# A change to a kernel

A Trainium2 kernel in raw Bass. Each change is traced through the code before it is run; then its result is given, and at the end why.

## The inputs

From the reference program:

~~~python
kernel_name = 'mk_audio_tower_d2_tok_aud1d256_r4_42f6e2'
~~~

The reference program's inputs, by name, type and shape:

~~~text
x: float32 [16, 4096]
L0_attn_Q: float32 [8, 32, 64]
L0_attn_K: float32 [8, 32, 64]
L0_attn_VO: float32 [8, 64, 64]
L0_ffn_gate_w: float32 [64, 16]
L0_ffn_gate_b: float32 [16]
L0_ffn_w1: float32 [16, 64, 128]
L0_ffn_b1: float32 [16, 128]
L0_ffn_w2: float32 [16, 128, 64]
L0_ffn_b2: float32 [16, 64]
L0_ffn_gamma: float32 [64]
L0_ffn_beta: float32 [64]
L1_attn_Wqk: float32 [128, 64]
L1_attn_Wv: float32 [64, 64]
L1_attn_Wpos: float32 [8, 3]
L1_attn_bpos: float32 [8]
L1_attn_Wproj: float32 [64, 64]
L1_attn_bproj: float32 [64]
L1_attn_gating: float32 [8]
L1_ffn_router_w: float32 [8, 64]
L1_ffn_w1: float32 [8, 64, 64]
L1_ffn_b1: float32 [8, 64]
L1_ffn_w2: float32 [8, 64, 64]
L1_ffn_b2: float32 [8, 64]
~~~

## The kernel

This version passes the check below. Parts that the changes do not touch are left out, as marked.

~~~python
from contextlib import ExitStack
import numpy as np
import concourse.bass as bass
from concourse import mybir
ALU = mybir.AluOpType
ACT = mybir.ActivationFunctionType
AX = mybir.AxisListType
F32 = mybir.dt.float32
F32R = mybir.dt.float32r
BF16 = mybir.dt.bfloat16
U32 = mybir.dt.uint32
P = 128
# ... lines 13 to 20 left out
D = WIN
WALL = 16 * P + 4 * P
Q0, K0, V0 = 0, 256, 512
# ... lines 24 to 27 left out
NT = 2 * B
H = 8
PAIRS = H // 2
UNITS = B * PAIRS
CH = 8
TC = NT // CH
EPS = 1e-5
# ... lines 35 to 39 left out
def bc(ap, shape):
    return ap.broadcast_to(shape)
# ... lines 42 to 44 left out
    def __init__(self, eng, sem):
        self.eng, self.sem, self.n, self.base = eng, sem, 0, 0
# ... lines 47 to 58 left out
def tower(nc, x, taps, consts, w_raw, gate_b0, w1_01, b1_0, w2_0, b2_0, gamma,
          split_sel, wpos, wproj, bproj, b1_1, w2_1, b2_1, out):
    with ExitStack() as ctx:
        def sb(name, shape, dt=F32):
            return ctx.enter_context(nc.sbuf_tensor(name, shape, dt))
        ps = ctx.enter_context(nc.psum_tensor("ps", [P, 8, 512], F32))
        res = sb("res", [P, NT, D])
        vall = sb("vall", [P, 2, H, B, D // H])
        cols_area = sb("cols_area", [P, B + 1, 2 * P])
        xab = cols_area[:].rearrange("p b q -> p (b q)").bitcast(BF16).rearrange("p (k b q) -> p k b q", k=2, b=B + 1)
        columns = [xab[:, k, 0:B].rearrange("p b q -> p (b q)").rearrange("p (c q) -> p c q", c=CH) for k in range(2)]
        cst = sb("cst", [P, consts.shape[1]])
        ident_b = sb("ident_b", [P, P], BF16)
        fold = sb("fold", [P, D])
        small = sb("small", [P, 5 + H])
        rowsc = sb("rowsc", [P, 3, NT])
        w64 = sb("w64", [P, 3, W64], BF16)
# ... lines 76 to 80 left out
        bprojb = sb("bprojb", [P, D])
        gb = sb("gb", [P, 2, D])
        posw = sb("posw", [P, 5, H])
        gbs = sb("gbs", [P, 16])
        b1s = [sb("b1s0", [P, 16]), sb("b1s1", [P, 4])]
        w2s = [sb("w2s0", [P, 16, D]), sb("w2s1", [P, 4, D])]
        wall = sb("wall", [P, WALL])
        wst = [wall[:, 0:16 * P], wall[:, 16 * P:WALL]]
        gates = sb("gates", [P, 24])
        b2s = sb("b2s", [P, 8])
        b2p = sb("b2p", [3 * 32, D], BF16)
        selb = sb("selb", [3 * 8, 4, P], BF16)
        big = sb("big", [P, 8 * 2048])
        mid = sb("mid", [P, 6 * 1024])
        pos_t = sb("pos_t", [P, H, 2, 256])
        tail = sb("tail", [P, 2 * 256 + 64 + 2 * 512])
        x2 = big[:, 11264:15360].rearrange("p (t a d) -> p t a d", t=NT, a=2)
        column_rest = [tail[:, 576:1088], tail[:, 1088:1600], big[:, 15360:15872], big[:, 15872:16384]]
# ... lines 99 to 102 left out
        o_sel1 = o_dist + 2 * 256
# ... lines 104 to 110 left out
        def sem(name):
            held.append(nc.alloc_semaphore(name))
            return held[-1]
        def phase(program):
            program()
            nc.clear_and_free_semaphores(held)
            held.clear()
            nc.all_engine_barrier()
        def chain(eng, name):
            return Chain(eng, sem(name))
        def tokens():
# ... lines 122 to 146 left out
            with nc.Block() as block:
# ... lines 148 to 178 left out
                    def squares(g):
                        act.wait_ge(s_ft, g + 1)
                        nc.scalar.activation(power[:, g // 2, 8 * (g % 2):8 * (g % 2) + 8],
                                             ps[:, 4 + g].rearrange("p (b k) -> p b k", b=8), ACT.Square).then_inc(s_pw, 1)
# ... lines 183 to 212 left out
                def _(dve):
# ... lines 214 to 263 left out
                    rows = res[:].rearrange("p (b t) d -> p t b d", t=2)
# ... lines 265 to 269 left out
                def _(pool):
                    link = chain(pool, "tok_pool")
                    nc.gpsimd.memset(wps[:], 0.0).then_inc(s_wz, 1)
                    link(nc.gpsimd.memset(xab[:, :, B], 0.0))
                    pool.wait_ge(s_cst, 16)
                    link(nc.gpsimd.tensor_copy(ident_b[:], ident))
                    link(nc.gpsimd.tensor_tensor(fold[:], ident[:, 0:D], ident[:, D:P], ALU.add))
                    pool.wait_ge(s_md, 1)
                    link(nc.gpsimd.tensor_tensor(lo[0:D], raw_rest[0:D], md[0:D], ALU.subtract))
                @block.tensor
                def _(pe):
                    def turn(g):
                        for n, m in enumerate((3, 2, 0)):
                            pe.wait_ge(s_prod, 3 * g + n + 1)
                            for c in range(4):
                                pair = product[g % 2][m].rearrange("p b j -> p (b j)")[:, P * c:P * c + P]
                                last = nc.tensor.matmul(ps[:, g, P * c:P * c + P], pair, ident, start=(n == 0 and c == 0), stop=(n == 2 and c == 3))
                        last.then_inc(s_z, 1)
# ... lines 288 to 294 left out
                    for g in range(GROUPS + 1):
                        if g < GROUPS:
                            turn(g)
# ... lines 298 to 448 stand in the diff
                self.parts = work[:, 0:6 * n].rearrange("p (t s) -> p t s", t=n)
                self.both = work[:, 6 * n:8 * n].rearrange("p (t s) -> p t s", t=n)
                self.var, self.rs, self.nh = (work[:, 8 * n + k * n:9 * n + k * n] for k in range(3))
                self.step = work[:, 11 * n:11 * n + 1]
                self.shift, self.minus = work[:, 12 * n:13 * n], work[:, 13 * n:14 * n]
                self.s_half_way = sem(tag + "_norm_shift")
                self.s_var, self.s_rs, self.s_nh = sem(tag + "_norm_var"), sem(tag + "_norm_rsd"), sem(tag + "_minus_half")
# ... lines 456 to 462 left out
            def variance(self):
# ... lines 464 to 467 left out
                nc.vector.tensor_scalar(self.var, self.both[:, :, 1], EPS, None, ALU.add).then_inc(self.s_var, 1)
            def root(self, pool, i):
                pool.wait_ge(self.s_var, i + 1)
                nc.gpsimd.tensor_tensor(self.rs, self.var, self.nh, ALU.pow).then_inc(self.s_rs, 1)
            def root_and_shift(self, pool, i):
                pool.wait_ge(self.s_var, i + 1)
                nc.gpsimd.tensor_tensor(self.rs, self.var, self.nh, ALU.pow).then_inc(self.s_half_way, 1)
                pool.wait_ge(self.s_half_way, 2 * i + 1)
                nc.gpsimd.tensor_tensor(self.shift, self.both[:, :, 0], self.rs, ALU.mult).then_inc(self.s_half_way, 1)
                pool.wait_ge(self.s_half_way, 2 * i + 2)
                nc.gpsimd.tensor_tensor(self.shift, self.minus, self.shift, ALU.subtract).then_inc(self.s_rs, 1)
            def normed(self, out_, tiles, t):
                return nc.vector.tensor_scalar(out_, tiles, self.both[:, t, 0:1], self.rs[:, t:t + 1], ALU.subtract, ALU.mult)
# ... lines 481 to 485 left out
        gamma_beta = bass.AP(tensor=gamma.tensor, offset=0, ap=[[0, P], [D, 2], [1, D]])
        pos_in = bass.AP(tensor=wpos.tensor, offset=0, ap=[[0, P], [H, 5], [1, H]])
        bproj = bass.AP(tensor=bproj.tensor, offset=0, ap=[[0, P], [1, D]])
# ... lines 489 to 491 left out
        def attention0_and_experts0(block, later):
            scale = D ** -0.5
            QUADS = 2
# ... lines 495 to 505 left out
            xs = [take_a(256).bitcast(BF16).rearrange("p (k q) -> p k q", k=2) for _ in range(2)]
# ... lines 507 to 513 left out
            M = ps[:, 7]
            OT = ps[:, 7, 0:2 * D].rearrange("p (t d) -> p t d", t=2)
            s_xs, s_pr, s_out = (sem("L0_" + n) for n in ("xs_ready", "projected", "projection_in_sbuf"))
            s_S, s_mx, s_E, s_inv, s_A, s_AT, s_at = (sem("L0_" + n) for n in (
                "scores", "minus_max", "exps", "inverse_sums", "probabilities", "probabilities_turned", "turned_in_sbuf"))
            s_PV, s_O, s_OT, s_add = (sem("L0_" + n) for n in ("outputs", "outputs_in_sbuf", "outputs_turned", "added"))
            s_pad, s_nx, s_scaled = sem("L0_padded"), sem("L0_next_normed"), sem("L0_next_scaled")
            link = chain(nc.vector, "L0_dve")
# ... lines 522 to 527 stand in the diff
                par, g = at(k)
                return (KN, 1 - par) if g == 0 else (V1N, 1 - par)
# ... lines 530 to 532 left out
            E = 16
            DUOS = E // 2
            RING = 4
# ... lines 536 to 543 left out
            xc = [tile(9344), tile(9856)]
# ... lines 545 to 558 left out
            s_xf, s_tr, s_xc = (sem("e0_" + n) for n in ("x_fetched", "x_turned", "x_columns"))
# ... lines 560 to 571 left out
            def _(pe):
# ... lines 573 to 624 left out
                def duos(c, q):
                    known = isinstance(c, int)
                    for e in range(DUOS):
# ... lines 628 to 630 left out
                        elif not known or c < CH - 1:
                            pe.wait_ge(s_xc, c + 2)
# ... lines 633 to 640 left out
                        if e == TURN_SUM and (not known or c >= 1):
# ... lines 642 to 660 stand in the diff
                    for tq in range(2):
                        for i in range(4):
                            r = slice(32 * i, 32 * i + 32)
                            last = nc.tensor.matmul(S[:, i, tq], q32[par][r, g, P * tq:P * tq + P], k32[par][r, g], start=True, stop=True)
                    last.then_inc(s_S, 1)
                def turn(r, R):
                    pe.wait_ge(s_A, R + 1)
                    for j in range(2):
                        if not isinstance(R, int) or R >= 1:
                            pe.wait_ge(s_at, 2 * R - 1 + j)
                        for c in range(2):
                            for tq in range(2):
                                last = nc.tensor.transpose(AT[:, j, c, P * tq:P * tq + P], e_sb[r % 4][:, j, tq, P * c:P * c + P], ident)
                        last.then_inc(s_AT, 1)
# ... lines 675 to 689 left out
                def slot(j, k, more=True, route=None):
                    N = 2 * QUADS * j + k
# ... lines 692 to 694 left out
                    if more or k < 2 * QUADS - 1:
                        pe.wait_ge(s_E, 2 * N + 2)
                        if g == 1:
                            pe.wait_ge(s_out, 2 * N + 4)
# ... lines 699 to 706 stand in the diff
                        pe.wait_ge(s_out, 2 * N + (2 if not more and par == 1 else 6))
                        outputs_turn(1 - par)
                    if not known or N >= 1:
                        outputs(2 * k - 1, 2 * N - 1)
                    if route:
# ... lines 712 to 718 stand in the diff
                    turn(2 * k + 1, 2 * N + 1)
                    if g == 0:
# ... lines 721 to 734 stand in the diff
                with pe.Fori(1, B // 2 - 1) as j:
# ... lines 736 to 739 left out
                for c in range(2):
                    pe.wait_ge(s_nx, 2 * c + 2)
                    pe.wait_ge(s_E, 4 * B - 1)
                    for k in range(TC):
                        last = nc.tensor.transpose(ps[:, c, P * k:P * k + P], x2[:, TC * c + k].rearrange("p a d -> p (a d)"), ident)
# ... lines 745 to 750 stand in the diff
                outputs_turn((B - 1) % 2)
# ... lines 752 to 764 left out
            def _(act):
                def columns_out(c, q):
                    act.wait_ge(s_tr, c + 1)
                    if not isinstance(c, int) or c >= 2:
                        act.wait_ge(s_h, DUOS * (c - 1))
                    nc.scalar.activation(xc[q], X if not isinstance(c, int) or c >= 2 else ps[:, c], ACT.Copy).then_inc(s_xc, 1)
                def gap(c):
                    act.wait_ge(s_dv, c + 1)
                    nc.scalar.activation(wts[:, 0], wts[:, 0], ACT.Exp).then_inc(s_ex, 1)
# ... lines 774 to 782 left out
                def next_scale(c, tiles):
                    act.wait_ge(e0_norm.s_rs, c + 1)
                    for t in tiles:
                        one = slice(TC * c + t, TC * c + t + 1)
                        nc.scalar.activation(x2[:, one], bc(res[:, one].unsqueeze(2), [P, 1, 2, D]), ACT.Identity,
                                             scale=e0_norm.rs[:, t:t + 1], bias=e0_norm.shift[:, t:t + 1]).then_inc(s_e0_nx, 1)
# ... lines 789 to 815 left out
                            weights(c + 1, 1 - q)
# ... lines 817 to 823 stand in the diff
                def exps(r, R):
                    act.wait_ge(s_mx, R + 1)
                    if not isinstance(R, int) or R >= 4:
                        act.wait_ge(s_AT, 2 * (R - 3))
                    for jj in range(2):
                        for tq in range(2):
                            last = nc.scalar.activation(e_sb[r % 4][:, jj, tq, 0:NW], S[:, 2 * (r % 2) + jj, tq, 0:NW], ACT.Exp, scale=-1.0,
                                                        bias=minus[r % 4][:, jj, tq:tq + 1], accum_out=total[r % 4][:, jj, tq:tq + 1])
                    last.then_inc(s_E, 1)
                def o_out(b, par):
# ... lines 834 to 836 left out
                    nc.scalar.activation(o_sb[par], O[:, par], ACT.Copy).then_inc(s_O, 1)
                def slot(j, k, more=True, then=None):
                    N = 2 * QUADS * j + k
# ... lines 840 to 842 left out
                    if (not known or N >= 1) and (more or (par, g) in ((0, 0), (0, 1))):
# ... lines 844 to 847 left out
                        project_out(*second_of(k - 1), FIRST + 2 * N - 1)
                    if more or par == 0:
                        if g == 0 and (not known or b >= 1):
                            act.wait_ge(s_S, 2 * b)
# ... lines 852 to 873 stand in the diff
                    for k in range(2 * QUADS):
                        slot(j, k)
                for k in range(2 * QUADS):
                    slot(B // 2 - 1, k, False, (lambda: columns_first()) if k == 2 * QUADS - 2 else None)
# ... lines 878 to 884 stand in the diff
                    duos(c, c % 2)
                later.next_scale, later.own_scale = next_scale, own_scale
            @block.vector
            def _(dve):
                def best(c):
                    dve.wait_ge(s_lg, c + 1)
                    nc.vector.tensor_tensor(lg, ROUTE(c, 2)[:, 0:TC * E].rearrange("p (t e) -> p t e", t=TC), bc(gbs[:].unsqueeze(1), [P, TC, E]), ALU.add).then_inc(s_lc, 1)
# ... lines 892 to 895 left out
                    nc.vector.tensor_tensor(wts[:, 0], v8[:, :, 1], v8[:, :, 0], ALU.subtract).then_inc(s_dv, 1)
# ... lines 897 to 983 left out
                def maxima(r):
                    a = r % 2
                    nc.vector.tensor_reduce(minus[r % 4], S[:, 2 * a:2 * a + 2, :, 0:NW], AX.X, ALU.min).then_inc(s_mx, 1)
                def inverses(r, R):
                    dve.wait_ge(s_E, R + 1)
                    if not isinstance(R, int) or R >= 4:
                        dve.wait_ge(s_A, R - 3)
                    nc.vector.reciprocal(inverse[r % 4], total[r % 4]).then_inc(s_inv, 1)
# ... lines 992 to 1001 left out
                def slot(j, k, more=True, route=None):
                    N = 2 * QUADS * j + k
# ... lines 1004 to 1007 left out
                    if unit:
# ... lines 1009 to 1014 stand in the diff
                    copy(2 * k, 2 * N)
                    if unit:
                        inverses(2 * k + 2, 2 * N + 2)
# ... lines 1018 to 1022 left out
                    if route:
                        route()
# ... lines 1025 to 1038 stand in the diff
                for k in range(2 * QUADS - 1):
                    slot(B // 2 - 1, k, False)
# ... lines 1041 to 1046 left out
                add(B - 1)
                dve.wait_ge(s_add, B)
# ... lines 1049 to 1054 stand in the diff
                later.finish, later.next_norm = finish, next_norm
            @block.gpsimd
            def _(pool):
                def fetch_chunk(c):
                    pool.wait_ge(s_tr, c)
                    nc.gpsimd.tensor_copy(xf, x2[:, span(TC * c, TC)].rearrange("p t a d -> p (t a d)")).then_inc(s_xf, 1)
# ... lines 1061 to 1073 left out
                def duos(c):
# ... lines 1075 to 1081 left out
                    for h in ((0, 1), (2,), (3,), (4,), (5,), (6,), (7,), ())[c]:
                        pos_scores(h)
# ... lines 1084 to 1092 stand in the diff
                def normalise(b):
                    norm.root(pool, b)
                    pool.wait_ge(norm.s_rs, b + 1)
                    for n in range(2):
                        t = 2 * b + n
                        last = nc.gpsimd.tensor_scalar(x2[:, t], bc(res[:, t].unsqueeze(1), [P, 2, D]), norm.both[:, n, 0:1], norm.rs[:, n:n + 1],
                                                       ALU.subtract, ALU.mult)
                    last.then_inc(s_scaled, 1)
# ... lines 1101 to 1114 stand in the diff
                            fetch(b + 2, b % 2)
# ... lines 1116 to 1134 left out
            def _(sp):
                def spread(c, q):
                    known = isinstance(c, int)
                    sp.wait_ge(s_ct, c + 1)
                    there = spread_w[span(c, 1)].rearrange("o e q -> (o e) q")
                    sp.dma_start(there, ct[q][0:E]).then_inc(s_cd, 16)
                    sp.wait_ge(s_cd, 16 * (c + 1))
                    for e in range(DUOS):
                        s = DUOS * c + e
                        if not known or s >= RING:
# ... lines 1145 to 1150 stand in the diff
                spread(1, 1)
                with sp.Fori(1, CH // 2) as j:
                    spread(2 * j, 0)
                    spread(2 * j + 1, 1)
                sp.wait_ge(s_sel, 16)
                for n in range(RING):
                    sp.wait_ge(s_cb[n], 32 * (DUOS // RING * CH))
# ... lines 1158 to 1164 left out
        def attention1_and_experts1(block, e0):
            scale = (D // H) ** -0.5
            QUADS = 2
# ... lines 1168 to 1179 left out
            xs = [take(256).bitcast(BF16).rearrange("p (k q) -> p k q", k=2) for _ in range(2)]
            o_sb = [take(512).rearrange("p (g q) -> p g q", g=QUADS) for _ in range(2)]
            rest = [take(256) for _ in range(2)]
# ... lines 1183 to 1185 left out
            RING = 8
# ... lines 1187 to 1197 left out
            Y = ps[:, 6, 384:512].rearrange("p (t d) -> p t d", t=2)
# ... lines 1199 to 1201 left out
            s_xs, s_qkp, s_hi, s_rest, s_md, s_parts = (sem("L1_" + n) for n in ("xs_ready", "qk_projected", "qk_hi", "qk_rest", "qk_mid", "parts_ready"))
            s_st, s_q, s_k = (sem("L1_" + n) for n in ("stacked", "q_in_sbuf", "k_in_sbuf"))
            s_S, s_max, s_mhl, s_mtp, s_qm = (sem("L1_" + n) for n in ("scores", "max", "max_parts", "max_turned", "q_with_max"))
            s_T, s_E, s_v, s_PV, s_O = (sem("L1_" + n) for n in ("turned_scores", "exps", "values_padded", "outputs", "outputs_in_sbuf"))
# ... lines 1206 to 1211 left out
            posT = pos_t
            pvT = [tail[:, 256 * n:256 * n + 256] for n in range(2)]
# ... lines 1214 to 1220 stand in the diff
            PART = 3 * E
            half = NT // 2
            c3 = mid[:, 3072:3072 + NT * 48].bitcast(BF16).rearrange("p (t r s) -> p t r s", t=NT, r=3)
# ... lines 1224 to 1236 left out
            s_tr, s_xc, s_lg, s_lc, s_dv, s_ex = (sem("e1_" + n) for n in ("x_turned", "x_columns", "logits", "logits_out", "gap", "gap_exp"))
            s_c3, s_ctp, s_ct, s_pad3 = (sem("e1_" + n) for n in ("weight_parts", "weights_turned", "weights_ready", "weight_parts_zeroed"))
            s_h, s_hid, s_cb, s_wgt, s_w2 = (sem("e1_" + n) for n in ("hidden", "activated", "weights_spread", "weighted", "second_done"))
            s_ysb, s_yt, s_done, s_out = (sem("e1_" + n) for n in ("sum_in_sbuf", "sum_turned", "added", "stored"))
# ... lines 1241 to 1245 left out
            def _(pe):
                def project(b, par):
                    pe.wait_ge(s_xs, b + 1)
                    if not isinstance(b, int) or b >= 1:
                        pe.wait_ge(s_rest, b)
                    if not isinstance(b, int) or b >= 4:
                        pe.wait_ge(s_otr, b - 3)
                    if not isinstance(b, int) or b >= 5:
                        pe.wait_ge(s_fin, b - 4)
                    for n, kind in enumerate((0, 0, 1)):
                        last = nc.tensor.matmul(QK, w64[:, n, QK1], xs[par][:, kind], start=(n == 0), stop=(n == 2))
                    last.then_inc(s_qkp, 1)
# ... lines 1258 to 1340 left out
                def x_columns(c):
                    if c < 2:
                        pe.wait_ge(e0.s_hid, e0.duos)
                    elif c == 2:
                        pe.wait_ge(e0.s_m, e0.duos)
                    pe.wait_ge(e0.s_e0_nx, TC * c + TC)
                    cols.turn(pe, c)
# ... lines 1348 to 1573 left out
                def high(b, par):
                    act.wait_ge(s_qkp, b + 1)
                    if not isinstance(b, int) or b >= 2:
                        act.wait_ge(s_st, PAIRS * (b - 1))
                    nc.scalar.activation(parts[par][:, 0], QK, ACT.Copy).then_inc(s_hi, 1)
# ... lines 1579 to 1663 left out
                def columns_out(c):
                    act.wait_ge(s_tr, c + 1)
                    nc.scalar.activation(xcol[:, c], ps[:, X_BANK[c]], ACT.Copy).then_inc(s_xc, 1)
# ... lines 1667 to 1928 left out
                def fetch(b, par):
                    if not isinstance(b, int) or b >= 2:
                        pool.wait_ge(s_qkp, b - 1)
                    pool.wait_ge(cols.s_lo, b // 2 + 1)
                    pool.wait_ge(cols.s_h2, b // 2 + 1)
                    nc.gpsimd.tensor_copy(xs[par], xab[:, :, b]).then_inc(s_xs, 1)
# ... lines 1935 to 2012 left out
            def _(sp):
                def store(c):
                    sp.wait_ge(s_done, c + 1)
                    for tq in range(2):
                        for first, n in ((0, 112), (112, 16 - tq)):
                            src = res[first:first + n].rearrange("p (b t) d -> p b t d", t=2)
                            sp.dma_start(out[bass.ds(2 * c, 2), P * tq + first:P * tq + first + n].rearrange("b w d -> w b d"),
                                         src[:, bass.ds(2 * c, 2), tq]).then_inc(s_out, 16)
                with sp.Fori(0, CH) as c:
                    store(c)
                sp.wait_ge(s_out, 16 * 4 * CH)
        class Later:
            pass
        def experts0_to_experts1():
            later = Later()
            with nc.Block() as block:
# ... lines 2029 to 2035 stand in the diff
    n = (SIG - 1) * UP + 1
# ... lines 2037 to 2058 left out
    cols = np.where(k < NB, np.cos(ang * k), np.sin(ang * (k - NB + 1)))
# ... lines 2060 to 2088 left out
    gamma_beta = np.stack([a["L0_ffn_gamma"], a["L0_ffn_beta"]])
# ... lines 2090 to 2104 left out
        "b2_1": np.tile(np.concatenate([a["L1_ffn_b2"]] * 3 + [np.zeros((8, D), np.float32)]), (3, 1)),
# ... lines 2106 to 2116 left out
~~~

## The check

Each version is built for the chip and then run in the instruction-level simulator with its race detector on. The run must end, and the outputs must be finite and agree with the reference within bounds. A version can fail by a data race, a semaphore race, a deadlock, NaN or inf, wrong values, a read of memory that it has not written, or a refusal by the build. The simulator fills memory that was never written with NaN and refuses most reads of bytes that still belong to an earlier tile.

## Change 1, to the kernel above

~~~diff
--- before.py
+++ after.py
@@ -298,151 +298,35 @@
                         if g >= 1:
                             transform(g - 1)
         class ColumnParts:
-            def __init__(self, tag, xa, xb, copy_on_dve):
-                self.xa, self.xb, self.copy_on_dve = xa, xb, copy_on_dve
+            def __init__(self, tag, xa, xb, banks, rests):
+                self.xa, self.xb, self.banks, self.rests = xa, xb, banks, rests
                 self.s_tr, self.s_hi, self.s_h2, self.s_r, self.s_md, self.s_lo = (
                     sem(f"{tag}_{n}") for n in ("turned", "x_hi", "x_hi_again", "x_rest", "x_mid", "x_lo"))
             def turned(self, c):
-                return ps[:, (0, 1, 5)[c % 3]]
+                return ps[:, self.banks[c % len(self.banks)]]
+            def left(self, c):
+                return self.rests[c % len(self.rests)][D:P]
             def turn(self, pe, c):
-                if c >= 3:
-                    pe.wait_ge(self.s_r, c - 2)
+                if c >= len(self.banks):
+                    pe.wait_ge(self.s_r, c - len(self.banks) + 1)
                 for k in range(TC):
                     last = nc.tensor.transpose(self.turned(c)[:, P * k:P * k + P], x2[:, TC * c + k].rearrange("p a d -> p (a d)"), ident)
                 last.then_inc(self.s_tr, 1)
             def high(self, act, c):
                 act.wait_ge(self.s_tr, c + 1)
                 nc.scalar.activation(self.xa[:, c], self.turned(c), ACT.Copy).then_inc(self.s_hi, 1)
-                if not self.copy_on_dve:
-                    nc.scalar.activation(self.xb[0:D, c], self.turned(c)[0:D], ACT.Copy).then_inc(self.s_h2, 1)
             def middle(self, act, c):
                 act.wait_ge(self.s_r, c + 1)
-                nc.scalar.activation(self.xa[D:P, c], column_rest[c % 4][D:P], ACT.Copy).then_inc(self.s_md, 1)
+                nc.scalar.activation(self.xa[D:P, c], self.left(c), ACT.Copy).then_inc(self.s_md, 1)
             def rest(self, dve, c):
                 dve.wait_ge(self.s_hi, c + 1)
-                if not self.copy_on_dve:
-                    dve.wait_ge(self.s_h2, c + 1)
-                if c >= 4:
-                    dve.wait_ge(self.s_lo, c - 3)
-                nc.vector.tensor_tensor(column_rest[c % 4][D:P], self.turned(c)[D:P], self.xa[D:P, c], ALU.subtract).then_inc(self.s_r, 1)
-                if self.copy_on_dve:
-                    nc.vector.tensor_copy(self.xb[0:D, c], self.xa[0:D, c]).then_inc(self.s_h2, 1)
+                if c >= len(self.rests):
+                    dve.wait_ge(self.s_lo, c - len(self.rests) + 1)
+                nc.vector.tensor_tensor(self.left(c), self.turned(c)[D:P], self.xa[D:P, c], ALU.subtract).then_inc(self.s_r, 1)
+                nc.vector.tensor_copy(self.xb[0:D, c], self.xa[0:D, c]).then_inc(self.s_h2, 1)
             def low(self, pool, c):
                 pool.wait_ge(self.s_md, c + 1)
-                nc.gpsimd.tensor_tensor(self.xb[D:P, c], column_rest[c % 4][D:P], self.xa[D:P, c], ALU.subtract).then_inc(self.s_lo, 1)
-        class RowParts:
-            RING = 4
-            def __init__(self, tag, ra, rb, rest, turned):
-                self.ra, self.rb, self.rest, self.turned = ra, rb, rest, turned
-                self.s_hi, self.s_h2, self.s_rest, self.s_md, self.s_lo, self.s_tr, self.s_col = (
-                    sem(f"{tag}_{n}") for n in ("x_hi", "x_hi_again", "x_rest", "x_mid", "x_lo", "parts_turned", "x_columns"))
-            def high(self, act, c, tiles):
-                nc.scalar.activation(self.ra[:, c, :, 0], tiles, ACT.Copy).then_inc(self.s_hi, 1)
-                nc.scalar.activation(self.rb[:, c, :, 0], tiles, ACT.Copy).then_inc(self.s_h2, 1)
-            def subtract(self, dve, c, tiles):
-                dve.wait_ge(self.s_hi, c + 1)
-                nc.vector.tensor_tensor(self.rest[:, c], tiles, self.ra[:, c, :, 0], ALU.subtract).then_inc(self.s_rest, 1)
-            def middle(self, act, c):
-                act.wait_ge(self.s_rest, c + 1)
-                nc.scalar.activation(self.ra[:, c, :, 1], self.rest[:, c], ACT.Copy).then_inc(self.s_md, 1)
-            def low(self, pool, c):
-                pool.wait_ge(self.s_md, c + 1)
-                nc.gpsimd.tensor_tensor(self.rb[:, c, :, 1], self.rest[:, c], self.ra[:, c, :, 1], ALU.subtract).then_inc(self.s_lo, 1)
-            def turn(self, pe, c):
-                pe.wait_ge(self.s_lo, c + 1)
-                pe.wait_ge(self.s_h2, c + 1)
-                if c >= self.RING:
-                    pe.wait_ge(self.s_col, 2 * (c - self.RING) + 2)
-                for k, rows in enumerate((self.ra, self.rb)):
-                    for t in range(TC):
-                        last = nc.tensor.transpose(self.turned[:, c % self.RING, k, P * t:P * t + P],
-                                                   rows[:, c, t].rearrange("p a d -> p (a d)"), ident_b[:])
-                last.then_inc(self.s_tr, 1)
-            def columns_out(self, dve, c):
-                dve.wait_ge(self.s_tr, c + 1)
-                for k in range(2):
-                    nc.vector.tensor_copy(columns[k][:, c], self.turned[:, c % self.RING, k]).then_inc(self.s_col, 1)
-        def attention_prep0():
-            sq = mid[:, 0:2048].rearrange("p (t d) -> p t d", t=NT)
-            xc = mid[:, 2048:4096].rearrange("p (t d) -> p t d", t=NT)
-            xr = big[:, 0:2048].rearrange("p (c t d) -> p c t d", c=CH, t=TC)
-            half_rows = lambda n: big[:, 2048 * n:2048 * n + 2048].bitcast(BF16).rearrange("p (c t a d) -> p c t a d", c=CH, t=TC, a=2)
-            rest = big[:, 6144:8192].rearrange("p (c t d) -> p c t d", c=CH, t=TC)
-            turned = ps[:, 0:4].bitcast(BF16).rearrange("p i (k q) -> p i k q", k=2)
-            s_xc, s_sq, s_var, s_sd, s_x = (sem(f"a0_{n}") for n in ("centred", "squared", "var", "sd", "normed"))
-            s_w, s_b2 = sem("a0_weights_in"), sem("a0_output_biases_in")
-            rows = RowParts("a0", half_rows(1), half_rows(2), rest, turned)
-            half = NT // 2
-            halves = [slice(0, half), slice(half, NT)]
-            mean, var, sd = rowsc[:, 0], rowsc[:, 1], rowsc[:, 2]
-            with nc.Block() as block:
-                @block.vector
-                def _(dve):
-                    link = chain(dve, "a0_dve")
-                    def normed(c):
-                        q = slice(TC * c, TC * c + TC)
-                        nc.vector.tensor_tensor(xr[:, c], xc[:, q], bc(sd[:, q].unsqueeze(2), [P, TC, D]), ALU.mult).then_inc(s_x, 1)
-                    for s in halves:
-                        link(nc.vector.tensor_reduce(mean[:, s], res[:, s], AX.X, ALU.add))
-                        link(nc.vector.tensor_scalar(mean[:, s], mean[:, s], -1.0 / D, None, ALU.mult))
-                        nc.vector.tensor_tensor(xc[:, s], res[:, s], bc(mean[:, s].unsqueeze(2), [P, half, D]), ALU.add).then_inc(s_xc, 1)
-                    for n, s in enumerate(halves):
-                        dve.wait_ge(s_sq, n + 1)
-                        link(nc.vector.tensor_reduce(var[:, s], sq[:, s], AX.X, ALU.add))
-                        nc.vector.tensor_scalar(var[:, s], var[:, s], 1.0 / D, EPS, ALU.mult, ALU.add).then_inc(s_var, 1)
-                    dve.wait_ge(s_xc, 2)
-                    for n, s in enumerate(halves):
-                        dve.wait_ge(s_sd, n + 1)
-                        link(nc.vector.reciprocal(sd[:, s], sd[:, s]))
-                    for c in range(CH + 3):
-                        if c < CH:
-                            normed(c)
-                        if 1 <= c <= CH:
-                            rows.subtract(dve, c - 1, xr[:, c - 1])
-                        if c >= 3:
-                            rows.columns_out(dve, c - 3)
-                @block.scalar
-                def _(act):
-                    for n, s in enumerate(halves):
-                        act.wait_ge(s_xc, n + 1)
-                        nc.scalar.activation(sq[:, s], xc[:, s], ACT.Square).then_inc(s_sq, 1)
-                    for n, s in enumerate(halves):
-                        act.wait_ge(s_var, n + 1)
-                        nc.scalar.activation(sd[:, s], var[:, s], ACT.Sqrt).then_inc(s_sd, 1)
-                    for c in range(CH + 1):
-                        if c < CH:
-                            act.wait_ge(s_x, c + 1)
-                            rows.high(act, c, xr[:, c])
-                        if c >= 1:
-                            rows.middle(act, c - 1)
-                @block.tensor
-                def _(pe):
-                    for c in range(CH):
-                        rows.turn(pe, c)
-                @block.gpsimd
-                def _(pool):
-                    link = chain(pool, "a0_pool")
-                    pool.wait_ge(s_b2, 16)
-                    raw_b, rest_b = (mid[0:96, 4096 + D * n:4096 + D * n + D] for n in range(2))
-                    hi, md = (mid[0:96, 4224 + D * n // 2:4224 + D * n // 2 + D // 2].bitcast(BF16) for n in range(2))
-                    link(nc.gpsimd.tensor_copy(hi, raw_b))
-                    link(nc.gpsimd.tensor_tensor(rest_b, raw_b, hi, ALU.subtract))
-                    link(nc.gpsimd.tensor_copy(md, rest_b))
-                    link(nc.gpsimd.tensor_copy(b2p[0:32], raw_b[0:32]))
-                    link(nc.gpsimd.tensor_copy(b2p[32:64], rest_b[32:64]))
-                    link(nc.gpsimd.tensor_tensor(b2p[64:96], rest_b[64:96], md[64:96], ALU.subtract))
-                    link(nc.gpsimd.tensor_copy(selb[0:24].rearrange("p e f -> p (e f)"), cst[0:24, o_sel1:o_sel1 + 4 * P]))
-                    for c in range(CH):
-                        rows.low(pool, c)
-                @block.sync
-                def _(sp):
-                    sp.dma_start(mid[0:96, 4096:4096 + D], b2_1).then_inc(s_b2, 16)
-                    sp.wait_ge(s_b2, 16)
-                    n = 0
-                    for dst, src in ((w2s[0][:], w2_0), (w2s[1][:], w2_1), (bprojb[:], bproj), (gb[:], gamma_beta), (b2s[:], b2_0), (wall[:], w1_01)):
-                        sp.dma_start(dst, src).then_inc(s_w, 16)
-                        n += 16
-                    sp.wait_ge(s_w, n)
+                nc.gpsimd.tensor_tensor(self.xb[D:P, c], self.left(c), self.xa[D:P, c], ALU.subtract).then_inc(self.s_lo, 1)
         class TileNorm:
             def __init__(self, tag, link, work, n):
                 self.link, self.n = link, n
@@ -522,6 +406,19 @@
             norm = TileNorm("L0", link, norm_work, 2)
             QN, KN, V0N, V1N = range(4)
             FIRST = 5
+            FIRST_BANK = [ps[:, n] for n in (7, 0, 7, 7)]
+            sq = mid[:, 0:2048].rearrange("p (t d) -> p t d", t=NT)
+            xcen = mid[:, 2048:4096].rearrange("p (t d) -> p t d", t=NT)
+            mean, var, sd = rowsc[:, 0], rowsc[:, 1], rowsc[:, 2]
+            PREP = [slice(0, 2 * TC), slice(2 * TC, 5 * TC), slice(5 * TC, NT)]
+            s_cen, s_sq, s_var, s_sd, s_inv0, s_x, s_xp = (sem(f"a0_{n}") for n in (
+                "centred", "squared", "var", "sd", "inverse_sd", "normed", "normed_by_gpsimd"))
+            s_b2, s_big_w = sem("a0_output_biases_in"), sem("a0_weights_in")
+            cols = ColumnParts("a0", *columns, (5, 6, 4), [pos_t[:, h].rearrange("p c q -> p (c q)") for h in range(H)])
+            def sd_at(c):
+                return bc(sd[:, TC * c:TC * c + TC].unsqueeze(2).unsqueeze(3), [P, TC, 2, D])
+            def centred_twice(c):
+                return bc(xcen[:, TC * c:TC * c + TC].unsqueeze(2), [P, TC, 2, D])
             def at(k):
                 return (k // QUADS) % 2, k % QUADS
             def first_of(k):
@@ -642,19 +539,28 @@
                             sum_turn(c - 1, 1 - q, known and c == CH - 1)
                         if e == WEIGHTS and (not known or c < CH - 1):
                             weights(c + 1)
-                def project(n, par, i):
-                    if not isinstance(i, int) or i >= 1:
+                def x_columns(c):
+                    if c < 2:
+                        pe.wait_ge(s_x, c + 1)
+                    else:
+                        pe.wait_ge(s_xp, c - 1)
+                    cols.turn(pe, c)
+                def project(n, par, i, M=M, batch=None):
+                    x_of = xs[par] if batch is None else xab[:, :, batch]
+                    if not isinstance(i, int) or i >= 3:
                         pe.wait_ge(s_out, i)
+                    elif i == 2:
+                        pe.wait_ge(s_out, 1)
                     kinds = ((0, True, False), (0, False, False), (1, False, True))
                     if n in (QN, KN):
                         for g in range(2):
                             w = (Q0 if n == QN else K0) + P * g
                             for m, (kind, start, stop) in enumerate(kinds):
-                                last = nc.tensor.matmul(M[:, 256 * g:256 * g + 256], w64[:, m, w:w + P], xs[par][:, kind], start=start, stop=stop)
+                                last = nc.tensor.matmul(M[:, 256 * g:256 * g + 256], w64[:, m, w:w + P], x_of[:, kind], start=start, stop=stop)
                     else:
                         c = n - V0N
                         for m, (kind, start, stop) in enumerate(kinds):
-                            last = nc.tensor.matmul(M, xs[par][:, kind, P * c:P * c + P], w64[:, m, V0:V0 + H * D], start=start, stop=stop)
+                            last = nc.tensor.matmul(M, x_of[:, kind, P * c:P * c + P], w64[:, m, V0:V0 + H * D], start=start, stop=stop)
                     last.then_inc(s_pr, 1)
                 def scores(k):
                     par, g = at(k)
@@ -699,8 +605,11 @@
                         scores(k + 1)
                     if more or par == 0:
                         if g == 0:
-                            pe.wait_ge(s_xs, b + 2)
+                            pe.wait_ge(s_xs, b + 1)
                         project(*first_of(k), FIRST + 2 * N)
+                    if known and N == 0:
+                        x_columns(CH - 1)
+                        pe.wait_ge(cols.s_r, CH - 1)
                     turn(2 * k, 2 * N)
                     if g == 1 and (not known or b >= 1):
                         pe.wait_ge(s_O, b)
@@ -712,7 +621,7 @@
                         route()
                     if more or (par, g) == (0, 0):
                         if g == 1:
-                            pe.wait_ge(s_xs, b + 3)
+                            pe.wait_ge(s_xs, b + 2)
                             if not known or b >= 1:
                                 pe.wait_ge(s_add, b)
                         project(*second_of(k), FIRST + 2 * N + 1)
@@ -721,14 +630,25 @@
                         if not known or N >= 1:
                             pe.wait_ge(s_out, 2 * N + 4)
                             pe.wait_ge(s_O, b)
+                        else:
+                            pe.wait_ge(cols.s_r, CH)
                     outputs(2 * k, 2 * N)
-                pe.wait_ge(s_xs, 1)
-                for n in range(4):
-                    project(n, 0, n)
-                pe.wait_ge(s_xs, 2)
-                project(QN, 1, 4)
+                x_columns(0)
+                x_columns(1)
+                pe.wait_ge(cols.s_lo, 1)
+                pe.wait_ge(cols.s_h2, 1)
+                for n in (QN, KN):
+                    project(n, 0, n, FIRST_BANK[n], 0)
                 pe.wait_ge(s_out, 2)
                 scores(0)
+                project(V0N, 0, V0N, FIRST_BANK[V0N], 0)
+                x_columns(2)
+                project(V1N, 0, V1N, FIRST_BANK[V1N], 0)
+                x_columns(3)
+                x_columns(4)
+                project(QN, 1, 4, M, 1)
+                x_columns(5)
+                x_columns(6)
                 pe.wait_ge(s_out, 4)
                 for k in range(2 * QUADS):
                     slot(0, k)
@@ -745,6 +665,7 @@
                     last.then_inc(s_tr, 1)
                 slot(B // 2 - 1, 2 * QUADS - 1, False, route=lambda: logits(0, 0))
                 outputs(2 * 2 * QUADS - 1, 4 * B - 1)
+                pe.wait_ge(s_big_w, 16 * 6)
                 hidden(0, 0, 0)
                 pe.wait_ge(s_O, B)
                 pe.wait_ge(s_add, B - 1)
@@ -817,7 +738,7 @@
                 def columns_first():
                     columns_out(0, 0)
                     columns_out(1, 1)
-                def project_out(n, par, i):
+                def project_out(n, par, i, M=M):
                     act.wait_ge(s_pr, i + 1)
                     dst = (q32, k32)[n][par].rearrange("p g q -> p (g q)") if n < V0N else val[par][:, n - V0N]
                     nc.scalar.activation(dst, M, ACT.Copy, scale=-scale if n == QN else 1.0).then_inc(s_out, 1)
@@ -852,22 +773,51 @@
                         if g == 1 and (not known or b >= 1):
                             act.wait_ge(s_PV, 2 * QUADS * b)
                         project_out(*first_of(k), FIRST + 2 * N)
+                    if known and N == 0:
+                        cols.high(act, CH - 1)
                     if more or k < 2 * QUADS - 1:
                         exps(2 * k + 2, 2 * N + 2)
+                    if known and N < 2:
+                        for c in ((4, 5), (6, 7))[N]:
+                            cols.middle(act, c)
                     if g == 0 and (not known or b >= 1):
                         o_out(b - 1, 1 - par)
                     if more or k < 2 * QUADS - 1:
                         exps(2 * k + 3, 2 * N + 3)
                     if then:
                         then()
+                def squares(n):
+                    act.wait_ge(s_cen, n + 1)
+                    nc.scalar.activation(sq[:, PREP[n]], xcen[:, PREP[n]], ACT.Square).then_inc(s_sq, 1)
+                def root(n, tiles):
+                    act.wait_ge(s_var, n + 1)
+                    nc.scalar.activation(sd[:, tiles], var[:, tiles], ACT.Sqrt).then_inc(s_sd, 1)
+                nc.scalar.activation(small[:, 3:4], small[:, 2:3], ACT.Sqrt)
+                squares(0)
+                root(0, PREP[0])
+                cols.high(act, 0)
+                cols.high(act, 1)
+                cols.middle(act, 0)
+                squares(1)
+                squares(2)
+                cols.middle(act, 1)
+                for n in (QN, KN):
+                    project_out(n, 0, n, FIRST_BANK[n])
+                root(1, slice(2 * TC, NT))
+                nc.scalar.activation(gt, posw[:, 4], ACT.Exp, scale=-1.0).then_inc(s_g, 1)
                 act.wait_ge(s_pad, 4)
-                for n in range(2):
-                    project_out(n, 0, n)
-                for n in (V0N, V1N):
-                    project_out(n, 0, n)
+                project_out(V0N, 0, V0N, FIRST_BANK[V0N])
+                exps(0, 0)
+                project_out(V1N, 0, V1N, FIRST_BANK[V1N])
+                cols.high(act, 2)
+                cols.high(act, 3)
+                exps(1, 1)
+                cols.middle(act, 2)
+                cols.high(act, 4)
                 project_out(QN, 1, 4)
-                for r in range(2):
-                    exps(r, r)
+                cols.middle(act, 3)
+                cols.high(act, 5)
+                cols.high(act, 6)
                 for k in range(2 * QUADS):
                     slot(0, k)
                 with act.Fori(1, B // 2 - 1) as j:
@@ -878,7 +828,6 @@
                 gap(0)
                 o_out(B - 1, (B - 1) % 2)
                 weights(0, 0)
-                nc.scalar.activation(gt, posw[:, 4], ACT.Exp, scale=-1.0).then_inc(s_g, 1)
                 duos(0, 0)
                 duos(1, 1)
                 for c in range(2, CH):
@@ -1009,6 +958,8 @@
                         dve.wait_ge(s_S, N + 2)
                         maxima(2 * k + 2)
                         maxima(2 * k + 3)
+                    if known and N == 0:
+                        cols.rest(dve, CH - 1)
                     if g == 1 and (not known or b >= 1):
                         add(b - 1)
                         dve.wait_ge(s_add, b)
@@ -1025,14 +976,52 @@
                     copy(2 * k + 1, 2 * N + 1)
                     if unit:
                         inverses(2 * k + 3, 2 * N + 3)
+                def averages(tiles):
+                    link(nc.vector.tensor_reduce(mean[:, tiles], res[:, tiles], AX.X, ALU.add))
+                    link(nc.vector.tensor_scalar(mean[:, tiles], mean[:, tiles], -1.0 / D, None, ALU.mult))
+                def centre(n):
+                    tiles = PREP[n]
+                    count = tiles.stop - tiles.start
+                    nc.vector.tensor_tensor(xcen[:, tiles], res[:, tiles], bc(mean[:, tiles].unsqueeze(2), [P, count, D]), ALU.add).then_inc(s_cen, 1)
+                def variances(n, tiles):
+                    dve.wait_ge(s_sq, n + 1)
+                    link(nc.vector.tensor_reduce(var[:, tiles], sq[:, tiles], AX.X, ALU.add))
+                    nc.vector.tensor_scalar(var[:, tiles], var[:, tiles], 1.0 / D, EPS, ALU.mult, ALU.add).then_inc(s_var, 1)
+                def inverse_roots(n, tiles):
+                    dve.wait_ge(s_sd, n + 1)
+                    nc.vector.reciprocal(sd[:, tiles], sd[:, tiles]).then_inc(s_inv0, 1)
+                def normed(c):
+                    dve.wait_ge(s_inv0, 1)
+                    nc.vector.tensor_tensor(x2[:, TC * c:TC * c + TC], centred_twice(c), sd_at(c), ALU.mult).then_inc(s_x, 1)
+                others = slice(2 * TC, NT)
+                averages(PREP[0])
+                centre(0)
+                averages(others)
+                variances(0, PREP[0])
+                inverse_roots(0, PREP[0])
+                dve.wait_ge(s_cen, 1)
+                normed(0)
+                normed(1)
+                centre(1)
+                cols.rest(dve, 0)
+                centre(2)
+                cols.rest(dve, 1)
+                dve.wait_ge(s_sq, 2)
+                variances(2, others)
                 for n in range(4):
                     nc.vector.memset(e_sb[n][:, :, :, NW:NW + 1], 0.0).then_inc(s_pad, 1)
                 norm.start()
+                inverse_roots(1, others)
                 dve.wait_ge(s_S, 1)
                 for r in range(2):
                     maxima(r)
-                for r in range(2):
-                    inverses(r, r)
+                cols.rest(dve, 2)
+                cols.rest(dve, 3)
+                inverses(0, 0)
+                cols.rest(dve, 4)
+                inverses(1, 1)
+                cols.rest(dve, 5)
+                cols.rest(dve, 6)
                 for k in range(2 * QUADS):
                     slot(0, k)
                 link.loop(lambda j: [slot(j, k) for k in range(2 * QUADS)], 1, B // 2 - 1, 2 * 2)
@@ -1049,6 +1038,7 @@
                 norm.stats(res[:, span(2 * (B - 1), 2)])
                 dve.wait_ge(s_nx, B - 1)
                 norm.variance()
+                dve.wait_ge(s_big_w, 16 * 6)
                 for c in range(CH):
                     duos(c, c % 2)
                 add_part(CH - 1, 1, DUOS - 1)
@@ -1084,9 +1074,26 @@
                     if c >= 2:
                         next_root(c - 2)
                 def fetch(b, par):
-                    if not isinstance(b, int) or b >= 2:
+                    if b >= 2:
                         pool.wait_ge(s_pr, 4 * (b - 1))
+                    pool.wait_ge(cols.s_lo, b // 2 + 1)
+                    pool.wait_ge(cols.s_h2, b // 2 + 1)
                     nc.gpsimd.tensor_copy(xs[par], xab[:, :, b]).then_inc(s_xs, 1)
+                def normed(c):
+                    pool.wait_ge(s_inv0, 2)
+                    pool.wait_ge(s_cen, 3)
+                    nc.gpsimd.tensor_tensor(x2[:, TC * c:TC * c + TC], centred_twice(c), sd_at(c), ALU.mult).then_inc(s_xp, 1)
+                def output_biases():
+                    pool.wait_ge(s_b2, 16)
+                    raw_b, rest_b = (mid[0:96, 4096 + D * n:4096 + D * n + D] for n in range(2))
+                    hi, md = (mid[0:96, 4224 + D * n // 2:4224 + D * n // 2 + D // 2].bitcast(BF16) for n in range(2))
+                    link_p(nc.gpsimd.tensor_copy(hi, raw_b))
+                    link_p(nc.gpsimd.tensor_tensor(rest_b, raw_b, hi, ALU.subtract))
+                    link_p(nc.gpsimd.tensor_copy(md, rest_b))
+                    link_p(nc.gpsimd.tensor_copy(b2p[0:32], raw_b[0:32]))
+                    link_p(nc.gpsimd.tensor_copy(b2p[32:64], rest_b[32:64]))
+                    link_p(nc.gpsimd.tensor_tensor(b2p[64:96], rest_b[64:96], md[64:96], ALU.subtract))
+                    link_p(nc.gpsimd.tensor_copy(selb[0:24].rearrange("p e f -> p (e f)"), cst[0:24, o_sel1:o_sel1 + 4 * P]))
                 def weigh(r, R):
                     pool.wait_ge(s_inv, R + 1)
                     nc.gpsimd.tensor_tensor(e_sb[r % 4], e_sb[r % 4], bc(inverse[r % 4].unsqueeze(3), [P, 2, 2, 256]), ALU.mult).then_inc(s_A, 1)
@@ -1101,14 +1108,28 @@
                     pool.wait_ge(s_scaled, b + 1)
                     rs = res[:, span(2 * b, 2)]
                     nc.gpsimd.tensor_tensor(rs, rs, bc(gb[:, 1].unsqueeze(1), [P, 2, D]), ALU.add).then_inc(s_nx, 1)
-                for b in range(2):
-                    fetch(b, b)
+                link_p = chain(pool, "a0_pool")
+                cols.low(pool, 0)
+                cols.low(pool, 1)
+                pool.wait_ge(cols.s_lo, 2)
+                fetch(1, 1)
+                for c in range(2, CH):
+                    normed(c)
                 pool.wait_ge(norm.s_nh, 1)
                 pool.wait_ge(s_pad, 4)
                 for b in range(B):
                     for g in range(QUADS):
                         for R in (4 * b + 2 * g, 4 * b + 2 * g + 1):
                             weigh(R, R)
+                        if b < 3:
+                            pool.wait_ge(s_A, 4 * b + 2 * g + 2)
+                            cols.low(pool, 2 * b + g + 2)
+                            pool.wait_ge(cols.s_lo, 2 * b + g + 3)
+                        if (b, g) == (3, 0):
+                            pool.wait_ge(s_A, 4 * b + 2 * g + 2)
+                            output_biases()
+                        if (b, g) == (2, 0):
+                            pool.wait_ge(s_big_w, 16 * 6)
                         if g == 0 and b >= 2:
                             normalise(b - 2)
                         if g == 1 and b + 2 < B:
@@ -1145,6 +1166,11 @@
                             sp.wait_ge(s_m, s - RING + 1)
                         for j in range(2):
                             sp.dma_start(cb[e % RING][D * j:D * j + D], bc(there[2 * e + j:2 * e + j + 1], [D, 512])).then_inc(s_cb[e % RING], 16)
+                sp.dma_start(mid[0:96, 4096:4096 + D], b2_1).then_inc(s_b2, 16)
+                for dst, src in ((w2s[0][:], w2_0), (w2s[1][:], w2_1), (bprojb[:], bproj), (gb[:], gamma_beta), (b2s[:], b2_0), (wall[:], w1_01)):
+                    sp.dma_start(dst, src).then_inc(s_big_w, 16)
+                sp.wait_ge(s_b2, 16)
+                sp.wait_ge(s_big_w, 16 * 6)
                 spread(0, 0)
                 sp.wait_ge(s_PV, 4 * B)
                 sp.dma_start(raw_sel, split_sel).then_inc(s_sel, 16)
@@ -1214,7 +1240,7 @@
             s_val, s_vo, s_pt, s_ptc = (sem("a1_" + n) for n in ("values", "values_out", "pos_turned", "pos_turned_out"))
             s_pv, s_pvs, s_pvt, s_pvo = (sem("a1_" + n) for n in ("pos_values", "pos_values_in_sbuf", "pos_values_turned", "pos_values_out"))
             s_biased = sem("a1_bias_added")
-            cols = ColumnParts("a1", *columns, copy_on_dve=True)
+            cols = ColumnParts("a1", *columns, (0, 1, 5), column_rest)
             VALUES, POS, POS_OUT = (lambda c: ps[:, (4, 7)[c % 2]]), (lambda n: ps[:, 2 + n % 2, 0:256]), (lambda n: ps[:, 2 + n % 2, 256:512])
             HALF = H // 2
             E = 8
@@ -2029,7 +2055,6 @@
                 attention0_and_experts0(block, later)
                 attention1_and_experts1(block, later)
         phase(tokens)
-        phase(attention_prep0)
         phase(experts0_to_experts1)
 def tap_table():
     f = np.float32
~~~

### Trace

1. The diff, hunk by hunk.
- `ColumnParts`: takes bank and rest lists; the high copy of `xb[0:D]` is always on Vector. `RowParts` and `attention_prep0` go.
- Setup in `attention0_and_experts0`: `FIRST_BANK` 7,0,7,7; `sq` and `xcen` in `mid[0:4096]`; `rowsc`; semaphores `a0_*`; `cols` on banks 5,6,4 with eight rests in `pos_t`.
- PE: `x_columns`; `project` with bank and batch; `s_xs` thresholds one lower; new start order; `s_r` waits in slot 0; a `s_big_w` wait.
- ACT: squares, roots, high and middle copies, a dummy Sqrt on `small`, `gt` moved earlier.
- Vector: averages, centring, variances, `normed`, `rest`.
- GpSimd: `normed`, `low`, `fetch(1)`, `output_biases`, `s_big_w` wait.
- SP: bias and weight DMAs. a1 `cols` gets (0,1,5) and `column_rest`; the phase call goes.

2. Does a1 keep its behaviour? Three banks give the wait `c - 3 + 1 = c - 2`, and four rests give `c - 4 + 1 = c - 3`. Both equal the old constants, and the copy was already on Vector. Closed.

3. Sizes. `fetch` maps batch b to chunk `b // 2` and CH is 8, so B = 16, NT = 32 and TC = 4. `PREP` is 0:8, 8:20, 20:32. `x2` has 32·2·64 = 4096 columns. One `pos_t[:, h]` is 512 fp32, one chunk. `xcen` unsqueezed is [P,4,1,64] and `sd` [P,4,1,1], both broadcast to [P,4,2,64]. GpSimd operands here are SBUF only, as the Trainium skill's PSUM page demands.

4. Start-up, Vector and ACT. Could Vector read `mean` before it is written? The removed code also read `mean` straight after `link`, but the body of `Chain` is left out; uses such as two dependent `link` calls show it is the ordering tool. `centre(0)` gives s_cen 1; `squares(0)` s_sq 1; `variances(0)` s_var 1; `root(0)` s_sd 1; `inverse_roots(0)` s_inv0 1; `normed(0)` waits s_inv0 1 after s_cen 1, so `x2` chunks 0 and 1 have finished inputs. `variances(2, others)` waits `s_sq >= 3`, reached after all three squares. `root(1)` waits s_var 2, and the second inverse waits s_sd 2.

5. Start-up in a cycle? PE: turns 0,1 need s_x 1,2. ACT: high 0, high 1, middle 0 (s_r 1). Vector: `centre(1)`, rest 0 (s_hi 1), `centre(2)`, rest 1. ACT: squares 1,2, middle 1. GpSimd: low 0, giving s_lo 1. PE projects Q and K, and ACT takes both out, then runs `root(1)`. Vector, waiting for s_sd 2, then posts s_inv0 2, and GpSimd normalises chunks 2 to 7. The `s_pad` memsets sit before that wait, so V0's copy does not block. No edge points backwards.

6. Bank reuse by `FIRST_BANK`. Q in bank 7 and K in bank 0 need no wait. V0 (i = 2) overwrites bank 7 after `pe.wait_ge(s_out, 1)`, when Q is out. V1 waits s_out 3, so V0 is out. `scores(0)`, which may use bank 0, stands after s_out 2, so K is out. Q of batch 1 (i = 4) waits s_out 4. `FIRST = 5` waits s_out 5. Closed, including PE against ACT in bank 7.

7. Second part of start-up. Chunk c takes bank 5,6,4,5,6,4,5,6. Turn 3 waits s_r 1, turn 4 s_r 2, turn 5 s_r 3, turn 6 s_r 4. `rest(c)` waits `s_hi >= c + 1`, so s_r means that both readers of the bank are finished. PE's V1 follows turn 2, which needs s_xp 1. ACT waits s_pr 4 after `exps(0,0)`, whose s_mx comes from Vector after s_S 1. Vector's rest 4 needs high 4, which follows `exps(1,1)` (s_mx 2) and middle 2 (s_r 3). Rest 5 needs ACT's i = 4 copy, which needs s_pr 5 and hence s_out 4. All are reached.

8. Slot 0. PE: s_E 2, `scores(1)`, K of batch 1 on s_xs 1 and s_out 5, turn 7 (s_xp 6, s_r 5), then s_r 7. ACT: copy 5, high 7 (s_tr 8), exps 2 (s_mx 3), middles 4 and 5. Vector: maxima on s_S 2, rest 7 (s_hi 8), then `copy`. PE's turn into AT stands behind s_r 7, which frees banks 4 and 5; `outputs(0)` stands behind s_r 8, which frees bank 6. The definitions of S, AT and O are left out; the placement of those two waits fits AT on 4,5 and O on 6. No cycle is visible.

9. Does the shifted `s_xs` count hold? Only batches 1 to 15 are fetched, so batch b is increment b. K of batch b+1 waits b+1; Q of batch b+2 waits b+2. The largest wait is 15, and the increments number 15. `fetch(3)` overwrites xs[1] after s_pr 8, when i = 4 to 7 are done. Batches 0 and the first Q of 1 read `xab` after s_lo 1 and s_h2 1. Closed.

10. GpSimd lows. b = 0 runs low 2,3; b = 1 low 4,5; b = 2 low 6,7. `fetch(2)` needs s_lo 2, `fetch(4)` at b = 2 needs 3, `fetch(6)` at b = 4 needs 4. Middles 4,5 come in slot 0 and 6,7 in slot 1, before they are needed. Each low is followed by a wait, ending at s_lo 8. `normalise(0)` rewrites `x2` tiles 0,1 at b = 2 after s_lo 7, long after turn 0. Closed.

11. Moved DMAs. `gb` is used by normalisation from b = 2, after `pool.wait_ge(s_big_w, 16 * 6)`. `hidden` on PE and `duos` on Vector have the same full wait. Every waiter uses the total 96, so the skill's warning about two DMAs sharing a semaphore does not bite. `raw_b` lies at `mid[4096:]`, clear of `xcen`; `output_biases` waits s_b2. ACT does not read the expert weights itself. `b2p` is read only in layer 1, after later GpSimd work.

12. What about `activation(small[:, 3:4], small[:, 2:3], ACT.Sqrt)`? The writer of column 2 would be in left-out lines, as would a later user of column 3. Whether `mid[0:4288]` or `rowsc` collides with attention buffers also rests on left-out lines. `x2` was already live beside attention buffers through `normalise`, so it is less doubtful. The `gt` Exp reads `posw`, whose load is likewise unseen; it is followed by the same `s_g`.

13. Semaphores: about sixteen more in the merged phase. The full count cannot be formed.

14. Weighing. Every printed wait closes. The riskiest new access is PE's AT write over banks 4 and 5 in slot 0, closed by `pe.wait_ge(cols.s_r, CH - 1)`. The remaining doubt is aliasing in unseen allocations and the dummy Sqrt's input. The forecast is that it passes.

Verdict before the run: it passes the check (chance of passing: 75 in 100).

### Result

The version passed the check. It also gave the right result on a Trainium2 chip.

## Why change 1 passed

A near version failed with a data race:

~~~text
RaceCondition: Single-core race (core 0)
READ(big) without proper synchronization with prior op WRITE(big) which is Activation instruction #391, but this READ is only synchronized with Activation instructions through #390.
Prior Instruction I-2116 : ACT Activation wait:S[e0_x_turned]>=1 out=[dt.float32@big_set+9344:[[16384, 128], [1, 512]]] in=[dt.float32@ps_set:[[4096, 128], [1, 512]], 0, 1, 0] func=ActivationFunctionType.Copy  update:S[e0_x_columns]++1
[cut]
~~~

From that version to this one:

~~~diff
--- before.py
+++ after.py
@@ -412,5 +412,5 @@
             mean, var, sd = rowsc[:, 0], rowsc[:, 1], rowsc[:, 2]
             PREP = [slice(0, 2 * TC), slice(2 * TC, 5 * TC), slice(5 * TC, NT)]
-            s_xc, s_sq, s_var, s_sd, s_inv0, s_x, s_xp = (sem(f"a0_{n}") for n in (
+            s_cen, s_sq, s_var, s_sd, s_inv0, s_x, s_xp = (sem(f"a0_{n}") for n in (
                 "centred", "squared", "var", "sd", "inverse_sd", "normed", "normed_by_gpsimd"))
             s_b2, s_big_w = sem("a0_output_biases_in"), sem("a0_weights_in")
@@ -788,5 +788,5 @@
                         then()
                 def squares(n):
-                    act.wait_ge(s_xc, n + 1)
+                    act.wait_ge(s_cen, n + 1)
                     nc.scalar.activation(sq[:, PREP[n]], xcen[:, PREP[n]], ACT.Square).then_inc(s_sq, 1)
                 def root(n, tiles):
@@ -983,5 +983,5 @@
                     tiles = PREP[n]
                     count = tiles.stop - tiles.start
-                    nc.vector.tensor_tensor(xcen[:, tiles], res[:, tiles], bc(mean[:, tiles].unsqueeze(2), [P, count, D]), ALU.add).then_inc(s_xc, 1)
+                    nc.vector.tensor_tensor(xcen[:, tiles], res[:, tiles], bc(mean[:, tiles].unsqueeze(2), [P, count, D]), ALU.add).then_inc(s_cen, 1)
                 def variances(n, tiles):
                     dve.wait_ge(s_sq, n + 1)
@@ -1000,5 +1000,5 @@
                 variances(0, PREP[0])
                 inverse_roots(0, PREP[0])
-                dve.wait_ge(s_xc, 1)
+                dve.wait_ge(s_cen, 1)
                 normed(0)
                 normed(1)
@@ -1082,5 +1082,5 @@
                 def normed(c):
                     pool.wait_ge(s_inv0, 2)
-                    pool.wait_ge(s_xc, 3)
+                    pool.wait_ge(s_cen, 3)
                     nc.gpsimd.tensor_tensor(x2[:, TC * c:TC * c + TC], centred_twice(c), sd_at(c), ALU.mult).then_inc(s_xp, 1)
                 def output_biases():
~~~

The most fragile place is the name of the new "centred" semaphore. The same Python function later runs `s_xf, s_tr, s_xc = (sem("e0_" + n) ...`, and a nested function looks a name up when it is called, so it sees the last binding. That rule comes from the code's language.

In the near version the a0 semaphore was also bound to `s_xc`. `centre` therefore incremented `e0_x_columns`, and `squares`, Vector's own wait and GpSimd's `normed` waited on it. The preparation still ran, since producer and waiters agreed.

But three `centre` calls left that semaphore at 3 before any expert column was copied. PE's later waits on it could then pass up to three copies early: the printed `pe.wait_ge(s_xc, c + 2)` is met for c = 0 and 1 with no column copied. The wait that guards the first column, chunk 0, stands in left-out lines.

The message fits. The unordered write goes to big at 9344, which is `xc[0]`, waits `e0_x_turned` at 1, so it is chunk 0's copy in `columns_out`, and updates `e0_x_columns`. The reader is cut; it is likely a matmul on PE.

Here `s_cen` is bound once in the printed code, so `centre` counts only "a0_centred", and `s_xc` counts only the copies by `columns_out`.

The trace in hindsight. The forecast was right. Steps 4 to 10 close the waits, and their counts hold on recount: 3 squares, 15 `s_xs` increments against a largest wait of 15, 16 new semaphores. Step 4 follows s_cen but never asks whether a new name is bound again further down the function, which is where the near version broke; that risk went unchecked. Steps 4, 8, 12 and 13 rest partly on left-out lines: the body of `Chain`, the banks of S, AT and O, the buffer layout and the input of the dummy Sqrt, the semaphore total. The result settles these doubts for the check; the chip run shows a right output there too.

To carry over. When a preparation phase is merged into a function whose nested functions use semaphores by name, search the whole function for a second binding of each new name, since every closure called afterwards uses the last one.
